# A change to a kernel

A Trainium2 kernel in Tile for eight cores. Each change is traced through the code before it is run; then its result is given, and at the end why.

## The inputs

From the reference program:

~~~python
kernel_name = 'mk_conv_preact_d1_conv_nchw384_9683d1'
_drawn_inputs = setup_float32
def setup_float32(seed: int = 0):
    np.random.seed(seed)
    _w = jnp.asarray
    def _rec_inputs():
        import jax
        import jax.numpy as jnp
        _gk = jax.random.key(0)
        x = -0.0002221 + 1 * jax.random.normal(jax.random.fold_in(_gk, 1), (16, 384, 64, 64), jnp.float32)
        return x
    x = _rec_inputs()
    def _L0_conv_setup():
        import jax, jax.numpy as jnp
        import numpy as np
        DIM = 384
        HEAD_DIM = 32
        NUM_HEADS = DIM // HEAD_DIM
        DOWN = 2
        EPS = 1e-12
        def conv1x1(x, w, b):
            y = jnp.einsum('oc,bchw->bohw', w, x)
            if b is not None:
                y = y + b[None, :, None, None]
            return y
        key = jax.random.key(0)
        ks = jax.random.split(key, 7)
        s = 1.0 / np.sqrt(DIM)
        x = jax.random.normal(ks[0], (16, DIM, 64, 64), dtype=jnp.float32)
        qk_w = jax.random.normal(ks[1], (2 * DIM, DIM), dtype=jnp.float32) * s
        qk_b = jax.random.normal(ks[2], (2 * DIM,), dtype=jnp.float32) * 0.02
        v_w = jax.random.normal(ks[3], (DIM, DIM), dtype=jnp.float32) * s
        v_b = jax.random.normal(ks[4], (DIM,), dtype=jnp.float32) * 0.02
        proj_w = jax.random.normal(ks[5], (DIM, DIM), dtype=jnp.float32) * s
        proj_b = jax.random.normal(ks[6], (DIM,), dtype=jnp.float32) * 0.02
        temperature = jnp.ones((NUM_HEADS, 1, 1), dtype=jnp.float32)
        return {'x': x, 'qk_w': qk_w, 'qk_b': qk_b, 'v_w': v_w, 'v_b': v_b, 'proj_w': proj_w, 'proj_b': proj_b, 'temperature': temperature}
    _L0_conv_all = _L0_conv_setup()
    _L0_conv_in = {k: v for k, v in _L0_conv_all.items() if k in ('qk_w', 'qk_b', 'v_w', 'v_b', 'proj_w', 'proj_b', 'temperature', )}
    del _L0_conv_all
    return {
        "x": x,
        "L0_conv_qk_w": _L0_conv_in["qk_w"],
        "L0_conv_qk_b": _L0_conv_in["qk_b"],
        "L0_conv_v_w": _L0_conv_in["v_w"],
        "L0_conv_v_b": _L0_conv_in["v_b"],
        "L0_conv_proj_w": _L0_conv_in["proj_w"],
        "L0_conv_proj_b": _L0_conv_in["proj_b"],
        "L0_conv_temperature": _L0_conv_in["temperature"],
    }
def setup_float32(seed=0):
    import zlib
    import numpy as np
    out = dict(_drawn_inputs(seed))
    spreads = {'L0_conv_temperature': (1.0, 0.6)}
    factors = {'L0_conv_qk_w': 36.521, 'L0_conv_qk_b': 64.0, 'L0_conv_v_b': 22.959}
    for name, (base, spread) in spreads.items():
        noise = np.random.default_rng([zlib.crc32(name.encode()), seed]).standard_normal(out[name].shape)
        drawn = base * np.exp(spread * noise) if base else spread * noise
        out[name] = jnp.asarray(drawn.astype(out[name].dtype))
    for name, factor in factors.items():
        out[name] = (out[name] * factor).astype(out[name].dtype)
    return out
def setup_inputs():
    return {k: jnp.asarray(v).astype(jnp.bfloat16) for k, v in setup_float32(0).items()}
~~~

## The kernel

This version passes the check below.

~~~python
from concourse import bass, mybir
from concourse.libnrt import ArmIdentity, PhysicalAddress
from concourse.replica_groups import get_dma_mask_from_physical
BF = mybir.dt.bfloat16
F32 = mybir.dt.float32
ALU = mybir.AluOpType
AF = mybir.ActivationFunctionType
AX = mybir.AxisListType
ET = mybir.EngineType
C = 384
KC = 3
UPX = 1024
NU = 4
NB = 2
NPIX = 4096
NDS = 1024
FLOOR = (1e-12 / 32.0) ** 2
def input_shard_spec():
    return {"x": (("core_a", "core_b", "hbm"), None, None, None)}
def _arm_table():
    table = {}
    for k in range(512):
        arm = ArmIdentity(k, n=512)
        table[(arm.node_id_4, arm.logical)] = arm.pa
    return table
def kernel(tc, ins, outs):
    nc = tc.nc
    out = outs[0]
    x = ins["x"]
    qk_w, qk_b = ins["L0_conv_qk_w"], ins["L0_conv_qk_b"]
    v_w, v_b = ins["L0_conv_v_w"], ins["L0_conv_v_b"]
    p_w, p_b = ins["L0_conv_proj_w"], ins["L0_conv_proj_b"]
    temp = ins["L0_conv_temperature"]
    phys = _arm_table()
    xv = x.rearrange("b (k p) h w -> b p k (h w)", p=128)
    ov = out.rearrange("b (k p) h w -> b p k (h w)", p=128)
    with (
        tc.sbuf_pool(name="persist", bufs=1) as pp,
        tc.sbuf_pool(name="work", bufs=1) as wp,
        tc.sbuf_pool(name="recvp", bufs=1) as rp,
        tc.psum_pool(name="ps", bufs=1) as psp,
        nc.allow_non_contiguous_dma(reason="small vectors"),
    ):
        recv = [
            [rp.tile([128, 2, KC, 512], BF, name=f"recv_{s}_{j}") for j in range(2)]
            for s in range(1, 8)
        ]
        def ps(name, tag, shape=(128, 512), dt=F32):
            return psp.tile(list(shape), dt, name=name, tag=tag, bufs=1)
        with tc.collective(
            replica_groups=[list(range(8))],
            shared_outs=[t[:] for r in recv for t in r],
            sems=16,
        ) as cc:
            arrive = [[cc.sems[2 * (s - 1) + j] for j in range(2)] for s in range(1, 8)]
            credit = cc.sems[14:16]
            pieces = []
            first_tile = pp.tile([128, 2, KC, 256], BF, name="x_first")
            for b in range(NB):
                cuts = [256, 256, 512] if b == 0 else []
                cuts += [UPX] * ((NPIX - sum(cuts)) // UPX)
                px, row = 0, []
                for j, n in enumerate(cuts):
                    h = min(n, 512)
                    if n == 256:
                        t = first_tile[:, j : j + 1]
                    else:
                        t = pp.tile([128, n // h, KC, h], BF, name=f"x_{b}_{j}")[:]
                    row.append((t, px, n))
                    px += n
                pieces.append(row)
            def halves(b):
                out_ = []
                for t, px, n in pieces[b]:
                    h = min(n, 512)
                    out_ += [(t[:, j], px + j * h, h) for j in range(n // h)]
                return out_
            wqk = pp.tile([128, 6, C], BF, name="wqk")
            wv = pp.tile([128, KC, C], BF, name="wv")
            pw = pp.tile([128, KC, C], BF, name="pw")
            bcol = pp.tile([128, 2 * KC], BF, name="bcol")
            vbc = pp.tile([128, KC], BF, name="vbc")
            pbc = pp.tile([128, KC], BF, name="pbc")
            tcol = pp.tile([128, KC], BF, name="tcol")
            def load_x(b):
                for ap, px, n in sorted(halves(b), key=lambda h: (h[2] == 256, h[1])):
                    nc.sync.dma_start(out=ap, in_=xv[b][:, :, px : px + n])
            load_x(0)
            nc.sync.dma_start(out=wqk[:], in_=qk_w.rearrange("(t p) c -> p t c", p=128))
            nc.sync.dma_start(out=bcol[:], in_=qk_b.rearrange("(k p) -> p k", p=128))
            tv = temp.rearrange("(b g) i j -> g (b i j)", g=4)
            for g in range(4):
                nc.sync.dma_start(
                    out=tcol[32 * g : 32 * g + 32, :],
                    in_=tv[g : g + 1, :].broadcast_to([32, KC]),
                )
            nc.sync.dma_start(out=pw[:], in_=p_w.rearrange("(t p) c -> p t c", p=128))
            nc.sync.dma_start(out=wv[:], in_=v_w.rearrange("(t p) c -> p t c", p=128))
            nc.sync.dma_start(out=vbc[:], in_=v_b.rearrange("(k p) -> p k", p=128))
            nc.sync.dma_start(out=pbc[:], in_=p_b.rearrange("(k p) -> p k", p=128))
            load_x(1)
            ident = pp.tile([128, 128], BF, name="ident")
            indt = pp.tile([128, KC, 32], F32, name="indt")
            indTt = pp.tile([128, C], F32, name="indTt")
            gst = [pp.tile([128, 4], F32, name=f"gs{b}") for b in range(NB)]
            first_y = pp.tile([128, 2, KC, 256], BF, name="y_first")
            ones = pp.tile([128, 512], BF, name="ones")
            negs = pp.tile([128, 128], BF, name="negs")
            xT = pp.tile([128, 2 * NU, 400], BF, name="xT")
            adiag = pp.tile([128, KC, 128], BF, name="adiag")
            wqkT = [pp.tile([128, KC, C], BF, name=f"ws{q}") for q in range(2)]
            T01 = [pp.tile([128, KC, 2, 9], F32, name=f"T{b}") for b in range(NB)]
            trow = pp.tile([128, 2 * C], BF, name="trow")
            t2 = pp.tile([128, C], BF, name="t2")
            indb = pp.tile([128, 32], BF, name="indb")
            onesf = pp.tile([128, 1], F32, name="onesf")
            nc.scalar.preload_act_table_set("natural_log_exp_and_others")
            nc.vector.memset(ones[:], 1.0)
            nc.vector.memset(negs[:], -1.0 / NDS)
            for b in range(NB):
                nc.vector.memset(T01[b][:], 0.0)
                nc.vector.memset(gst[b][:], 0.0)
            nc.vector.memset(xT[:, :, C : C + 1], 1.0)
            nc.vector.memset(adiag[:], 0.0)
            nc.vector.memset(trow[:], 0.0)
            nc.vector.memset(t2[:], 0.0)
            nc.vector.memset(onesf[:], 1.0 / (12 * NPIX))
            nc.gpsimd.memset(ident[:], 0.0)
            nc.gpsimd.affine_select(
                out=ident[:], in_=ident[:], compare_op=ALU.not_equal, fill=1.0,
                base=0, pattern=[[-1, 128]], channel_multiplier=1,
            )
            tcs = pp.tile([128, KC], F32, name="tcs")
            def make_indicators():
                nc.gpsimd.memset(indt[:], 1.0 / (12 * NPIX))
                nc.gpsimd.affine_select(
                    out=indt[:], in_=indt[:], compare_op=ALU.is_ge, fill=0.0,
                    base=0, pattern=[[128, KC], [-12, 32]], channel_multiplier=1,
                )
                nc.gpsimd.affine_select(
                    out=indt[:], in_=indt[:], compare_op=ALU.is_ge, fill=0.0,
                    base=11, pattern=[[-128, KC], [12, 32]], channel_multiplier=-1,
                )
                nc.gpsimd.tensor_scalar(indb[:], indt[:, 2, :], 12.0 * NPIX, None, ALU.mult)
            def make_indicators_t():
                nc.gpsimd.memset(indTt[:], 1.0)
                nc.gpsimd.affine_select(
                    out=indTt[:], in_=indTt[:], compare_op=ALU.is_ge, fill=0.0,
                    base=0, pattern=[[1, C]], channel_multiplier=-12,
                )
                nc.gpsimd.affine_select(
                    out=indTt[:], in_=indTt[:], compare_op=ALU.is_ge, fill=0.0,
                    base=11, pattern=[[-1, C]], channel_multiplier=12,
                )
            def warm(n, tag, cols=512):
                t = ps("warm", tag)
                for _ in range(n):
                    nc.tensor.matmul(
                        t[:, 0:cols], lhsT=ones[:, 0:128], rhs=ones[:, 0:cols], start=True, stop=True
                    )
            def copy(eng, out_, in_):
                if eng is nc.scalar:
                    nc.scalar.copy(out_, in_)
                else:
                    eng.tensor_copy(out_, in_)
            def batch(b):
                first = b == 0
                sml = nc.gpsimd if first else nc.vector
                V = nc.vector
                T = T01[b]
                hv = halves(b)
                spans = [[] for _ in range(2 * NU)]
                for ap, px, n in hv:
                    spans[px // 512].append((ap, px % 512, n))
                G = [ps(f"G{k}", f"A{k}") for k in range(KC)]
                srow = ps("srow", "C0")
                rows = [
                    wp.tile([128, KC, 256], BF, name=f"rows{i}", tag="rows", bufs=3)
                    for i in range(2 * NU)
                ]
                tps, sqs = {}, {}
                last = 2 * NU - 1
                if first:
                    sqp = ps("sqp", "D1")
                proc = [*range(1, 2 * NU), 0] if first else [*range(2 * NU)]
                def square(i, k):
                    on_pool = first and k == 2 and i < last
                    on_act = (k < 2 and (i, k) != (4, 1)) or not first
                    tag = "sq" if on_pool else ("junka" if on_act else "junkv")
                    junk = wp.tile([128, 512], BF, name=tag, tag=tag, bufs=2 if on_pool else 1)
                    for j, (ap, off, n) in enumerate(spans[proc[i]]):
                        src, dst = ap[:, k, :], junk[:, off : off + n]
                        acc = T[:, k, 1, i + j : i + j + 1]
                        if on_pool:
                            nc.gpsimd.tensor_tensor(dst, src, src, ALU.mult)
                            sqs[i] = junk
                        elif on_act:
                            nc.scalar.activation(dst, src, AF.Square, accum_out=acc)
                        else:
                            V.scalar_tensor_tensor(
                                out=dst, in0=src, scalar=1.0, in1=src,
                                op0=ALU.mult, op1=ALU.mult, accum_out=acc,
                            )
                def square_sum(i):
                    for j in range(4):
                        nc.tensor.matmul(
                            sqp[:, 0:32], lhsT=sqs[i][:, j * 128 : j * 128 + 128], rhs=indb[:],
                            start=(i == 0 and j == 0), stop=(i == last - 1 and j == 3),
                        )
                def row_add(i):
                    for j, (ap, off, n) in enumerate(spans[proc[i]]):
                        rv = ap.rearrange("p k (r a w) -> p k r a w", a=2, w=64)
                        for k in range(KC):
                            dst = rows[i][:, k, off // 2 : (off + n) // 2].rearrange(
                                "p (r w) -> p r w", w=64
                            )
                            if i < last:
                                V.tensor_tensor(dst, rv[:, k, :, 0], rv[:, k, :, 1], ALU.add)
                            else:
                                V.scalar_tensor_tensor(
                                    out=dst, in0=rv[:, k, :, 0], scalar=1.0, in1=rv[:, k, :, 1],
                                    op0=ALU.mult, op1=ALU.add, accum_out=T[:, k, 0, 1 + j : 2 + j],
                                )
                def transp(i):
                    tp = tps[i] = ps(f"tp{i}", f"B{i % 2}")
                    for k in range(KC):
                        v = rows[i][:, k, :].rearrange("p (w e) -> p e w", e=2)
                        for j in range(2):
                            nc.tensor.matmul(
                                tp[:, k * 128 : (k + 1) * 128], lhsT=v[:, j], rhs=ident[:],
                                start=(j == 0), stop=(j == 1),
                            )
                def gram(i):
                    st, sp = i == 0, i >= 2 * NU - 2
                    skip = i == 2 * NU - 1
                    for k in range(KC):
                        nc.tensor.matmul(
                            G[k][:, k * 128 : C + 1], lhsT=xT[:, i, k * 128 : (k + 1) * 128],
                            rhs=xT[:, i, k * 128 : C + 1], start=st, stop=sp, skip_group_check=skip,
                        )
                    nc.tensor.matmul(
                        srow[:, 0:C], lhsT=negs[:], rhs=xT[:, i, 0:C], start=st, stop=skip
                    )
                wT = [None] * KC
                def w_transpose(k):
                    wT[k] = ps(f"wT{k}", ("B0", "B1", "D0")[k], (128, 2 * C), BF)
                    for o in range(6):
                        nc.tensor.transpose(
                            wT[k][:, o * 128 : (o + 1) * 128], wqk[:, o, k * 128 : (k + 1) * 128], ident[:]
                        )
                for i in range(2 * NU):
                    row_add(i)
                    transp(i)
                    if i == last:
                        copy(V, xT[:, i - 1, 0:C], tps[i - 1][:, 0:C])
                    for k in range(KC):
                        square(i, k)
                    if 0 < i < last:
                        copy(V, xT[:, i - 1, 0:C], tps[i - 1][:, 0:C])
                    if i > 0:
                        if first:
                            square_sum(i - 1)
                        gram(i - 1)
                if first:
                    make_indicators_t()
                    nc.gpsimd.tensor_scalar(tcs[:], tcol[:], float(2**30), None, ALU.mult)
                copy(nc.scalar, xT[:, last, 0:C], tps[last][:, 0:C])
                for k in range(KC):
                    V.tensor_copy(T[:, k, 0, 0:1], G[k][:, C : C + 1])
                if first:
                    sqc = wp.tile([128, 32], F32, name="sqc", tag="sqc", bufs=1)
                    V.tensor_copy(sqc[:], sqp[:, 0:32])
                gram(last)
                gp = ps("gp", "D1")
                for k in range(KC):
                    nc.tensor.matmul(
                        gp[0:32, 0:18], lhsT=indt[:, k, :],
                        rhs=T[:, k].rearrange("p a b -> p (a b)"),
                        start=(k == 0), stop=(k == KC - 1),
                    )
                if first:
                    nc.tensor.matmul(
                        gp[0:32, 17:18], lhsT=sqc[:], rhs=onesf[:], start=False, stop=True,
                        skip_group_check=True,
                    )
                for k in (2, 0, 1):
                    w_transpose(k)
                sc = wp.tile([128, KC], F32, name="sc", tag="sc", bufs=2)
                for k in range(KC):
                    V.tensor_copy(sc[:, k : k + 1], G[k][:, C : C + 1])
                srow_sb = wp.tile([128, C], F32, name="srow_sb", tag="srow_sb")
                nc.scalar.copy(srow_sb[:], srow[:, 0:C])
                gs = gst[b][0:32]
                V.tensor_reduce(gs[:, 0:2], gp[0:32, 0:18].rearrange("p (a b) -> p a b", a=2), AX.X, ALU.add)
                V.scalar_tensor_tensor(
                    out=gs[:, 2:3], in0=gs[:, 0:1], scalar=gs[:, 0:1], in1=gs[:, 1:2],
                    op0=ALU.mult, op1=ALU.subtract,
                )
                V.tensor_scalar(gs[:, 2:3], gs[:, 2:3], 0.0, 1e-5, ALU.min, ALU.subtract)
                nc.scalar.activation(gs[:, 3:4], gs[:, 2:3], AF.Ln, scale=-1.0)
                nc.scalar.activation(gs[:, 1:2], gs[:, 3:4], AF.Exp, scale=-0.5)
                Gc = wp.tile([128, KC, C], BF, name="Gc", tag="Gc", bufs=1)
                for k in range(KC):
                    V.scalar_tensor_tensor(
                        out=Gc[:, k, k * 128 : C], in0=srow_sb[:, k * 128 : C], scalar=sc[:, k : k + 1],
                        in1=G[k][:, k * 128 : C], op0=ALU.mult, op1=ALU.add,
                    )
                if first:
                    warm(3, "C0", 256)
                low = ps("low", "C0", (128, C), BF)
                nc.tensor.transpose(low[:, 0:128], Gc[:, 0, 128:256], ident[:])
                nc.tensor.transpose(low[:, 128:256], Gc[:, 0, 256:384], ident[:])
                bp = ps("bp", "D1")
                for k in range(KC):
                    nc.tensor.matmul(
                        bp[:, 2 * k : 2 * k + 2],
                        lhsT=indTt[:, k * 128 : (k + 1) * 128], rhs=gst[b][:, 0:2],
                        start=True, stop=True,
                    )
                nc.tensor.transpose(low[:, 256:384], Gc[:, 1, 256:384], ident[:])
                nc.scalar.copy(Gc[:, 1, 0:128], low[:, 0:128])
                nc.scalar.copy(Gc[:, 2, 0:256], low[:, 128:384])
                mr = wp.tile([128, KC, 2], F32, name="mr", tag="mr", bufs=2)
                V.tensor_copy(mr[:], bp[:, 0:6].rearrange("p (k t) -> p k t", t=2))
                ws = wqkT
                def w_scale(eng, part, k):
                    src = wT[k][:, part * C : (part + 1) * C]
                    if eng is nc.scalar:
                        nc.scalar.activation(ws[part][:, k, :], src, AF.Copy, scale=mr[:, k, 1:2])
                    else:
                        V.tensor_scalar(ws[part][:, k, :], src, mr[:, k, 1:2], None, ALU.mult)
                uf = wp.tile([128, KC], F32, name="uf", tag="uf", bufs=2)
                ub = wp.tile([128, KC], BF, name="ub", tag="ub", bufs=2)
                sml.tensor_scalar(uf[:], sc[:], 1.0 / NPIX, None, ALU.mult)
                V.tensor_tensor(ub[:], uf[:], mr[:, :, 0], ALU.subtract)
                w_scale(nc.scalar, 1, 0)
                w_scale(V, 1, 1)
                w_scale(nc.scalar, 1, 2)
                w_scale(V, 0, 1)
                w_scale(V, 0, 0)
                w_scale(nc.scalar, 0, 2)
                nm = wp.tile([128, KC, 2], BF, name="nm", tag="nm", bufs=2)
                nf = wp.tile([128, KC], F32, name="nf", tag="nf", bufs=2)
                sml.tensor_scalar(nf[:], mr[:, :, 0], -1.0, None, ALU.mult)
                sml.tensor_copy(nm[:, :, 0], nf[:])
                sml.tensor_tensor(nm[:, :, 1], nf[:], nm[:, :, 0], ALU.subtract)
                H = [wp.tile([128, KC, C], BF, name=f"H{p}", tag=f"H{p}", bufs=1) for p in range(2)]
                E = [wp.tile([128, KC, C], BF, name=f"E{p}", tag=f"E{p}", bufs=1) for p in range(2)]
                hp = [None, None]
                def h_one(part, k, c):
                    nc.tensor.matmul(
                        hp[part][c][:, 0:C], lhsT=Gc[:, k, c * 128 : (c + 1) * 128],
                        rhs=ws[part][:, k, :], start=(k == 0), stop=(k == KC - 1),
                    )
                def h_col(part, c):
                    for k in range(KC):
                        h_one(part, k, c)
                def h_mm(part, tags):
                    hp[part] = [ps(f"H{part}{c}", tags[c]) for c in range(KC)]
                    for k in range(KC):
                        for c in range(KC):
                            h_one(part, k, c)
                def h_evac(part, c, eng):
                    if eng is nc.scalar:
                        nc.scalar.activation(H[part][:, c, :], hp[part][c][:, 0:C], AF.Copy, scale=1.0 / 16384)
                    else:
                        V.tensor_scalar(H[part][:, c, :], hp[part][c][:, 0:C], 1.0 / 16384, None, ALU.mult)
                def e_mul(part, c):
                    V.tensor_tensor(E[part][:, c, :], H[part][:, c, :], ws[part][:, c, :], ALU.mult)
                h_mm(1, ("A0", "A1", "A2"))
                tp = ps("tcol", "D1")
                for j in range(2 * KC):
                    part, d = divmod(j, KC)
                    for k in range(KC):
                        nc.tensor.matmul(
                            tp[:, j : j + 1], lhsT=ws[part][:, k, d * 128 : (d + 1) * 128],
                            rhs=ub[:, k : k + 1], start=(k == 0), stop=(k == KC - 1),
                        )
                tc_b = wp.tile([128, 2 * KC], BF, name="tc_b", tag="tc_b", bufs=1)
                tq2 = wp.tile([128, KC], F32, name="tq2", tag="tq2", bufs=1)
                V.tensor_tensor(tc_b[:], tp[:, 0 : 2 * KC], bcol[:], ALU.add)
                for c in range(KC):
                    h_evac(1, c, nc.scalar)
                    e_mul(1, c)
                hp[0] = [ps(f"H0{c}", ("B0", "B1", "D0")[c]) for c in range(KC)]
                h_col(0, 0)
                trp = [None, None]
                for part in (1, 0):
                    trp[part] = ps(f"trow{part}", ("C0", "D1")[part])
                    for d in range(KC):
                        j = part * KC + d
                        nc.tensor.matmul(
                            trp[part][0:1, d * 128 : (d + 1) * 128], lhsT=tc_b[:, j : j + 1], rhs=ident[:],
                            start=True, stop=True,
                        )
                h_col(0, 1)
                h_col(0, 2)
                nc.scalar.copy(trow[0:1, C : 2 * C], trp[1][0:1, 0:C])
                V.tensor_tensor(t2[0:1, :], trow[0:1, C : 2 * C], trow[0:1, C : 2 * C], ALU.mult)
                V.tensor_tensor(tq2[:], tc_b[:, 0:KC], tc_b[:, 0:KC], ALU.mult)
                h_evac(0, 0, nc.scalar)
                e_mul(0, 0)
                h_evac(0, 1, nc.scalar)
                e_mul(0, 1)
                h_evac(0, 2, nc.scalar)
                e_mul(0, 2)
                nc.scalar.copy(trow[0:1, 0:C], trp[0][0:1, 0:C])
                nn = ps("nn", "C0")
                t2k = t2[:].rearrange("p (d g e) -> p d g e", d=KC, g=4)
                for g in range(4):
                    gsl = slice(32 * g, 32 * g + 32)
                    for k in range(KC):
                        ev = E[1][:, k, :].rearrange("p (d g e) -> p d g e", d=KC, g=4)
                        nc.tensor.matmul(
                            nn[gsl, 0:96], lhsT=ones[:, 0:32], rhs=ev[:, :, g], start=(k == 0), stop=False,
                        )
                    nc.tensor.matmul(
                        nn[gsl, 0:96], lhsT=ones[:, 0:32], rhs=t2k[:, :, g], start=False, stop=True,
                    )
                for d in range(KC):
                    for k in range(KC):
                        nc.tensor.matmul(
                            nn[:, 96 + d : 97 + d], lhsT=E[0][:, k, d * 128 : (d + 1) * 128],
                            rhs=ones[:, 0:1], start=(k == 0), stop=(k == KC - 1),
                        )
                S = ps("S", "D1")
                for g in range(4):
                    gsl = slice(32 * g, 32 * g + 32)
                    for d in range(KC):
                        hs = slice(d * 128 + 32 * g, d * 128 + 32 * g + 32)
                        for k in range(KC):
                            nc.tensor.matmul(
                                S[gsl, 32 * d : 32 * d + 32], lhsT=ws[0][:, k, hs],
                                rhs=H[1][:, k, hs], start=(k == 0), stop=False,
                            )
                        nc.tensor.matmul(
                            S[gsl, 32 * d : 32 * d + 32], lhsT=trow[:, hs],
                            rhs=trow[:, C + hs.start : C + hs.stop], start=False, stop=True,
                        )
                pTp = [ps(f"pT{k}", f"A{k}", (128, C), BF) for k in range(KC)]
                for k in range(KC):
                    for o in range(KC):
                        nc.tensor.transpose(
                            pTp[k][:, o * 128 : (o + 1) * 128], pw[:, o, k * 128 : (k + 1) * 128], ident[:]
                        )
                if first:
                    warm(6, "B0", 512)
                nrm = wp.tile([128, 99], F32, name="nrm", tag="nrm", bufs=1)
                V.tensor_scalar(nrm[:, 0:96], nn[:, 0:96], FLOOR, None, ALU.max)
                V.tensor_tensor(nrm[:, 96:99], nn[:, 96:99], tq2[:], ALU.add)
                V.tensor_scalar(nrm[:, 96:99], nrm[:, 96:99], FLOOR, None, ALU.max)
                nc.scalar.activation(nrm[:], nrm[:], AF.Ln, scale=float(2**30))
                nc.scalar.activation(nrm[:], nrm[:], AF.Exp, scale=-0.5)
                L = wp.tile([128, KC, 32], F32, name="L", tag="L", bufs=1)
                rq = wp.tile([128, KC], F32, name="rq", tag="rq", bufs=1)
                def bc(t):
                    return t[:].unsqueeze(2).broadcast_to([128, KC, 32])
                def flat(t):
                    return t[:].rearrange("p d e -> p (d e)")
                V.tensor_tensor(rq[:], tcs[:], nrm[:, 96:99], ALU.mult)
                V.tensor_tensor(flat(L), S[:, 0:96], nrm[:, 0:96], ALU.mult)
                V.tensor_tensor(L[:], L[:], bc(rq), ALU.mult)
                mx = wp.tile([128, KC], F32, name="mx", tag="mx", bufs=1)
                V.tensor_reduce(mx[:], L[:], AX.X, ALU.max)
                V.tensor_tensor(L[:], L[:], bc(mx), ALU.subtract)
                nc.scalar.activation(L[:], L[:], AF.Exp)
                for g in range(4):
                    gsl = slice(32 * g, 32 * g + 32)
                    copy(nc.scalar if g >= 2 or not first else nc.gpsimd, adiag[gsl, :, gsl], L[gsl])
                sm = wp.tile([128, KC], F32, name="sm", tag="sm", bufs=1)
                V.tensor_reduce(sm[:], L[:], AX.X, ALU.add)
                rs = wp.tile([128, KC], F32, name="rs", tag="rs", bufs=1)
                V.reciprocal(rs[:], sm[:])
                pTs = wp.tile([128, KC, C], BF, name="pTs", tag="pTs", bufs=1)
                for e in range(KC):
                    if e == 1:
                        nc.scalar.activation(pTs[:, e, :], pTp[e][:], AF.Copy, scale=rs[:, e : e + 1])
                    else:
                        V.tensor_scalar(pTs[:, e, :], pTp[e][:], rs[:, e : e + 1], None, ALU.mult)
                PA = wp.tile([128, KC, C], BF, name="PA", tag="PA", bufs=1)
                pap = [ps(f"PA{e}", ("B0", "B1", "D0")[e]) for e in range(KC)]
                for e in range(KC):
                    nc.tensor.matmul(pap[e][:, 0:C], lhsT=adiag[:, e, :], rhs=pTs[:, e, :], start=True, stop=True)
                copy(nc.scalar, PA[:, 0, :], pap[0][:, 0:C])
                copy(V, PA[:, 1, :], pap[1][:, 0:C])
                copy(nc.scalar, PA[:, 2, :], pap[2][:, 0:C])
                weff = wp.tile([128, KC, C], BF, name="weff", tag="weff", bufs=1)
                wep = [ps(f"We{c}", ("A0", "A1", "A2")[c]) for c in range(KC)]
                for c in range(KC):
                    for e in range(KC):
                        nc.tensor.matmul(
                            wep[c][:, 0:C], lhsT=wv[:, e, c * 128 : (c + 1) * 128], rhs=PA[:, e, :],
                            start=(e == 0), stop=(e == KC - 1),
                        )
                def w_evac(eng, c, lo, hi):
                    if eng is nc.scalar:
                        nc.scalar.activation(weff[:, c, lo:hi], wep[c][:, lo:hi], AF.Copy, scale=mr[:, c, 1:2])
                    else:
                        V.tensor_scalar(weff[:, c, lo:hi], wep[c][:, lo:hi], mr[:, c, 1:2], None, ALU.mult)
                w_evac(V, 0, 0, C)
                w_evac(nc.scalar, 1, 0, C)
                w_evac(V, 2, 0, C)
                bps = ps("bps", "C0")
                for o in range(KC):
                    osl = slice(o * 128, (o + 1) * 128)
                    for e in range(KC):
                        nc.tensor.matmul(
                            bps[:, o : o + 1], lhsT=PA[:, e, osl], rhs=vbc[:, e : e + 1],
                            start=(e == 0), stop=(e == KC - 1),
                        )
                for o in range(KC):
                    for c in range(KC):
                        nc.tensor.matmul(
                            bps[:, 4 + 2 * o : 6 + 2 * o], lhsT=weff[:, c, o * 128 : (o + 1) * 128],
                            rhs=nm[:, c, :], start=(c == 0), stop=(c == KC - 1),
                        )
                bo = wp.tile([128, KC], F32, name="bo", tag="bo", bufs=2)
                V.tensor_tensor(bo[:], bps[:, 0:KC], pbc[:], ALU.add)
                for j in range(2):
                    V.tensor_tensor(
                        bo[:], bo[:], bps[:, 4:10].rearrange("p (o j) -> p o j", j=2)[:, :, j], ALU.add
                    )
                for j, (ap, px, n) in enumerate(hv):
                    tags = (("B0", "B1", "D0"), ("A0", "A1", "A2"))[j % 2]
                    pt = [ps(f"o{o}", tags[o]) for o in range(KC)]
                    order = [(c, o) for c in range(KC) for o in range(KC)]
                    res = ap
                    if n == 256:
                        order = [(c, o) for o, c in order]
                        res = first_y[:, j]
                    for c, o in order:
                            nc.tensor.matmul(
                                pt[o][:, 0:n], lhsT=weff[:, c, o * 128 : (o + 1) * 128],
                                rhs=ap[:, c, :], start=(c == 0), stop=(c == KC - 1),
                            )
                    for o in range(KC):
                        V.scalar_tensor_tensor(
                            out=res[:, o, :], in0=pt[o][:, 0:n], scalar=bo[:, o : o + 1],
                            in1=ap[:, o, :], op0=ALU.add, op1=ALU.add,
                        )
            with tc.manual_schedule(engines={ET.PE, ET.Activation, ET.DVE, ET.Pool}):
                warm(6, "D1")
                make_indicators()
                batch(0)
                batch(1)
            rounds = [
                (b, first_y[:, px // 256 : px // 256 + 1] if n == 256 else t, px, n)
                for b in range(NB) for t, px, n in pieces[b]
            ]
            nr = len(rounds)
            with tc.manual_schedule(engines={ET.SP, ET.Pool}):
                for arm in tc.SwitchCoreId([ET.Pool, ET.SP]):
                    r = arm.logical % 8
                    base = arm.logical - r
                    if r == 0:
                        cc.wait_entry_barrier(synchronizes=[t[:] for q in recv for t in q])
                        def store(i, px, n, src):
                            h = min(n, 512)
                            for j in range(n // h):
                                lo = px + j * h
                                nc.sync.dma_start(out=ov[i][:, :, lo : lo + h], in_=src[:, j])
                        def own(k):
                            b, t, px, n = rounds[k]
                            store(b, px, n, t)
                        def landing(s, k):
                            n = rounds[k][3]
                            h = min(n, 512)
                            flat = recv[s - 1][k % 2][:].rearrange("p h k w -> p (h k w)")
                            return flat[:, 0 : KC * n].rearrange("p (h k w) -> p h k w", k=KC, w=h)
                        own(0)
                        own(1)
                        pending = []
                        def give_credit():
                            k, s = pending.pop(0)
                            peer = phys[(arm.node_id_4, base + s)]
                            mask = get_dma_mask_from_physical(arm.pa.phys, peer.phys)
                            cc.remote_sem_update(
                                credit[k % 2], pid=peer.pnc, routing_id=peer.rid,
                                dma_engine_mask=mask & -mask, release=[recv[s - 1][k % 2][:]],
                            )
                        for k, (b, t, px, n) in enumerate(rounds):
                            if k >= 2:
                                own(k)
                            for s in range(1, 8):
                                peer = phys[(arm.node_id_4, base + s)]
                                slot = recv[s - 1][k % 2]
                                n_in = get_dma_mask_from_physical(peer.phys, arm.pa.phys).bit_count()
                                cc.wait_inc(arrive[s - 1][k % 2], n_in, acquire=[slot[:]])
                                store(2 * s + b, px, n, landing(s, k))
                                if k + 2 < nr:
                                    pending.append((k, s))
                                if len(pending) > 3 or (pending and k + 2 >= nr):
                                    give_credit()
                        while pending:
                            give_credit()
                    else:
                        root = phys[(arm.node_id_4, base)]
                        mask = get_dma_mask_from_physical(arm.pa.phys, root.phys)
                        for k, (b, t, px, n) in enumerate(rounds):
                            if k >= 2:
                                cc.wait_inc(credit[k % 2], 1, acquire=[], block_collective=True)
                            cc.remote_dma(
                                recv[r - 1][k % 2][:].rearrange("p h k w -> p (h k w)")[:, 0 : KC * n],
                                t.rearrange("p h k w -> p (h k w)"),
                                remote_sem=arrive[r - 1][k % 2],
                                pid=root.pnc, routing_id=root.rid, dma_engine_mask=mask,
                            )
~~~

## The check

Each version is built for the chip and then run in the instruction-level simulator with its race detector on. The run must end, and the outputs must be finite and agree with the reference within bounds. A version can fail by a data race, a semaphore race, a deadlock, NaN or inf, wrong values, a read of memory that it has not written, or a refusal by the build. The simulator fills memory that was never written with NaN and refuses most reads of bytes that still belong to an earlier tile. Tile gives a tile its slot at its first write; tiles of one tag take their slots in the order in which the code first writes them, while other ready work may be reordered; a deadlock over slots is found when the kernel is built.

## Change 1, to the kernel above

~~~diff
--- before.py
+++ after.py
@@ -142,6 +142,7 @@
                     base=11, pattern=[[-128, KC], [12, 32]], channel_multiplier=-1,
                 )
                 nc.gpsimd.tensor_scalar(indb[:], indt[:, 2, :], 12.0 * NPIX, None, ALU.mult)
+            pbf = pp.tile([128, KC], F32, name="pbf")
             def make_indicators_t():
                 nc.gpsimd.memset(indTt[:], 1.0)
                 nc.gpsimd.affine_select(
@@ -264,6 +265,7 @@
                 if first:
                     make_indicators_t()
                     nc.gpsimd.tensor_scalar(tcs[:], tcol[:], float(2**30), None, ALU.mult)
+                    nc.gpsimd.tensor_copy(pbf[:], pbc[:])
                 copy(nc.scalar, xT[:, last, 0:C], tps[last][:, 0:C])
                 for k in range(KC):
                     V.tensor_copy(T[:, k, 0, 0:1], G[k][:, C : C + 1])
@@ -305,11 +307,6 @@
                         out=Gc[:, k, k * 128 : C], in0=srow_sb[:, k * 128 : C], scalar=sc[:, k : k + 1],
                         in1=G[k][:, k * 128 : C], op0=ALU.mult, op1=ALU.add,
                     )
-                if first:
-                    warm(3, "C0", 256)
-                low = ps("low", "C0", (128, C), BF)
-                nc.tensor.transpose(low[:, 0:128], Gc[:, 0, 128:256], ident[:])
-                nc.tensor.transpose(low[:, 128:256], Gc[:, 0, 256:384], ident[:])
                 bp = ps("bp", "D1")
                 for k in range(KC):
                     nc.tensor.matmul(
@@ -317,6 +314,9 @@
                         lhsT=indTt[:, k * 128 : (k + 1) * 128], rhs=gst[b][:, 0:2],
                         start=True, stop=True,
                     )
+                low = ps("low", "C0", (128, C), BF)
+                nc.tensor.transpose(low[:, 0:128], Gc[:, 0, 128:256], ident[:])
+                nc.tensor.transpose(low[:, 128:256], Gc[:, 0, 256:384], ident[:])
                 nc.tensor.transpose(low[:, 256:384], Gc[:, 1, 256:384], ident[:])
                 nc.scalar.copy(Gc[:, 1, 0:128], low[:, 0:128])
                 nc.scalar.copy(Gc[:, 2, 0:256], low[:, 128:384])
@@ -335,10 +335,22 @@
                 V.tensor_tensor(ub[:], uf[:], mr[:, :, 0], ALU.subtract)
                 w_scale(nc.scalar, 1, 0)
                 w_scale(V, 1, 1)
-                w_scale(nc.scalar, 1, 2)
+                w_scale(V, 1, 2)
                 w_scale(V, 0, 1)
-                w_scale(V, 0, 0)
-                w_scale(nc.scalar, 0, 2)
+                w_scale(nc.scalar, 0, 0)
+                w_scale(V, 0, 2)
+                if first:
+                    wvp = [ps("wvT0", "D1", (128, 2 * C), BF), ps("wvT1", "C0", (128, C), BF)]
+                    wvs = wp.tile([128, KC, C], BF, name="wvs", tag="wvs", bufs=1)
+                    wvsrc = [wvp[0][:, 0:C], wvp[0][:, C : 2 * C], wvp[1][:, 0:C]]
+                    for c in range(KC):
+                        for e in range(KC):
+                            nc.tensor.transpose(
+                                wvsrc[c][:, e * 128 : (e + 1) * 128], wv[:, e, c * 128 : (c + 1) * 128], ident[:]
+                            )
+                    for c in range(2):
+                        V.tensor_scalar(wvs[:, c, :], wvsrc[c], mr[:, c, 1:2], None, ALU.mult)
+                    nc.scalar.activation(wvs[:, 2, :], wvsrc[2], AF.Copy, scale=mr[:, 2, 1:2])
                 nm = wp.tile([128, KC, 2], BF, name="nm", tag="nm", bufs=2)
                 nf = wp.tile([128, KC], F32, name="nf", tag="nf", bufs=2)
                 sml.tensor_scalar(nf[:], mr[:, :, 0], -1.0, None, ALU.mult)
@@ -386,7 +398,7 @@
                 h_col(0, 0)
                 trp = [None, None]
                 for part in (1, 0):
-                    trp[part] = ps(f"trow{part}", ("C0", "D1")[part])
+                    trp[part] = ps(f"trow{part}", ("A0", "A1")[part])
                     for d in range(KC):
                         j = part * KC + d
                         nc.tensor.matmul(
@@ -396,15 +408,17 @@
                 h_col(0, 1)
                 h_col(0, 2)
                 nc.scalar.copy(trow[0:1, C : 2 * C], trp[1][0:1, 0:C])
+                nc.scalar.copy(trow[0:1, 0:C], trp[0][0:1, 0:C])
                 V.tensor_tensor(t2[0:1, :], trow[0:1, C : 2 * C], trow[0:1, C : 2 * C], ALU.mult)
                 V.tensor_tensor(tq2[:], tc_b[:, 0:KC], tc_b[:, 0:KC], ALU.mult)
                 h_evac(0, 0, nc.scalar)
                 e_mul(0, 0)
                 h_evac(0, 1, nc.scalar)
                 e_mul(0, 1)
-                h_evac(0, 2, nc.scalar)
-                e_mul(0, 2)
-                nc.scalar.copy(trow[0:1, 0:C], trp[0][0:1, 0:C])
+                V.scalar_tensor_tensor(
+                    out=E[0][:, 2, :], in0=hp[0][2][:, 0:C], scalar=1.0 / 16384, in1=ws[0][:, 2, :],
+                    op0=ALU.mult, op1=ALU.mult,
+                )
                 nn = ps("nn", "C0")
                 t2k = t2[:].rearrange("p (d g e) -> p d g e", d=KC, g=4)
                 for g in range(4):
@@ -444,22 +458,53 @@
                             pTp[k][:, o * 128 : (o + 1) * 128], pw[:, o, k * 128 : (k + 1) * 128], ident[:]
                         )
                 if first:
-                    warm(6, "B0", 512)
+                    bvp = ps("bvp", "C0")
+                    for e in range(KC):
+                        for c in range(KC):
+                            nc.tensor.matmul(
+                                bvp[:, 2 * e : 2 * e + 2], lhsT=wvs[:, c, e * 128 : (e + 1) * 128],
+                                rhs=nm[:, c, :], start=(c == 0), stop=(c == KC - 1),
+                            )
+                    vfirst = wp.tile([128, 2, KC, 256], BF, name="vfirst", tag="vfirst", bufs=1)
+                    vp = []
+                    for q in range(2):
+                        for e in range(KC):
+                            t = ps(f"v{q}{e}", ("B0", "B1", "D0")[e])
+                            vp.append(t)
+                            for c in range(KC):
+                                nc.tensor.matmul(
+                                    t[:, 0:256], lhsT=wvs[:, c, e * 128 : (e + 1) * 128],
+                                    rhs=first_tile[:, q, c, :], start=(c == 0), stop=(c == KC - 1),
+                                )
                 nrm = wp.tile([128, 99], F32, name="nrm", tag="nrm", bufs=1)
                 V.tensor_scalar(nrm[:, 0:96], nn[:, 0:96], FLOOR, None, ALU.max)
                 V.tensor_tensor(nrm[:, 96:99], nn[:, 96:99], tq2[:], ALU.add)
                 V.tensor_scalar(nrm[:, 96:99], nrm[:, 96:99], FLOOR, None, ALU.max)
-                nc.scalar.activation(nrm[:], nrm[:], AF.Ln, scale=float(2**30))
-                nc.scalar.activation(nrm[:], nrm[:], AF.Exp, scale=-0.5)
+                for lo, hi in ((0, 96), (96, 99)):
+                    nc.scalar.activation(nrm[:, lo:hi], nrm[:, lo:hi], AF.Ln, scale=float(2**30))
+                    nc.scalar.activation(nrm[:, lo:hi], nrm[:, lo:hi], AF.Exp, scale=-0.5)
                 L = wp.tile([128, KC, 32], F32, name="L", tag="L", bufs=1)
                 rq = wp.tile([128, KC], F32, name="rq", tag="rq", bufs=1)
                 def bc(t):
                     return t[:].unsqueeze(2).broadcast_to([128, KC, 32])
                 def flat(t):
                     return t[:].rearrange("p d e -> p (d e)")
+                V.tensor_tensor(flat(L), S[:, 0:96], nrm[:, 0:96], ALU.mult)
                 V.tensor_tensor(rq[:], tcs[:], nrm[:, 96:99], ALU.mult)
-                V.tensor_tensor(flat(L), S[:, 0:96], nrm[:, 0:96], ALU.mult)
                 V.tensor_tensor(L[:], L[:], bc(rq), ALU.mult)
+                if first:
+                    bv = wp.tile([128, KC], F32, name="bv", tag="bv", bufs=1)
+                    for j in range(2):
+                        V.tensor_tensor(
+                            bv[:], vbc[:] if j == 0 else bv[:],
+                            bvp[:, 0:6].rearrange("p (e j) -> p e j", j=2)[:, :, j], ALU.add,
+                        )
+                    def v_evac(q):
+                        for e in range(KC):
+                            nc.scalar.activation(
+                                vfirst[:, q, e, :], vp[q * KC + e][:, 0:256], AF.Identity, bias=bv[:, e : e + 1]
+                            )
+                    v_evac(0)
                 mx = wp.tile([128, KC], F32, name="mx", tag="mx", bufs=1)
                 V.tensor_reduce(mx[:], L[:], AX.X, ALU.max)
                 V.tensor_tensor(L[:], L[:], bc(mx), ALU.subtract)
@@ -484,6 +529,20 @@
                 copy(nc.scalar, PA[:, 0, :], pap[0][:, 0:C])
                 copy(V, PA[:, 1, :], pap[1][:, 0:C])
                 copy(nc.scalar, PA[:, 2, :], pap[2][:, 0:C])
+                if first:
+                    v_evac(1)
+                    for q in range(2):
+                        pt = [ps(f"y{q}{o}", ("B0", "B1", "D0")[o]) for o in range(KC)]
+                        for o in range(KC):
+                            for e in range(KC):
+                                nc.tensor.matmul(
+                                    pt[o][:, 0:256], lhsT=PA[:, e, o * 128 : (o + 1) * 128],
+                                    rhs=vfirst[:, q, e, :], start=(e == 0), stop=(e == KC - 1),
+                                )
+                            V.scalar_tensor_tensor(
+                                out=first_y[:, q, o, :], in0=pt[o][:, 0:256], scalar=pbf[:, o : o + 1],
+                                in1=first_tile[:, q, o, :], op0=ALU.add, op1=ALU.add,
+                            )
                 weff = wp.tile([128, KC, C], BF, name="weff", tag="weff", bufs=1)
                 wep = [ps(f"We{c}", ("A0", "A1", "A2")[c]) for c in range(KC)]
                 for c in range(KC):
@@ -521,21 +580,19 @@
                         bo[:], bo[:], bps[:, 4:10].rearrange("p (o j) -> p o j", j=2)[:, :, j], ALU.add
                     )
                 for j, (ap, px, n) in enumerate(hv):
+                    if n == 256:
+                        continue
                     tags = (("B0", "B1", "D0"), ("A0", "A1", "A2"))[j % 2]
                     pt = [ps(f"o{o}", tags[o]) for o in range(KC)]
-                    order = [(c, o) for c in range(KC) for o in range(KC)]
-                    res = ap
-                    if n == 256:
-                        order = [(c, o) for o, c in order]
-                        res = first_y[:, j]
-                    for c, o in order:
+                    for c in range(KC):
+                        for o in range(KC):
                             nc.tensor.matmul(
                                 pt[o][:, 0:n], lhsT=weff[:, c, o * 128 : (o + 1) * 128],
                                 rhs=ap[:, c, :], start=(c == 0), stop=(c == KC - 1),
                             )
                     for o in range(KC):
                         V.scalar_tensor_tensor(
-                            out=res[:, o, :], in0=pt[o][:, 0:n], scalar=bo[:, o : o + 1],
+                            out=ap[:, o, :], in0=pt[o][:, 0:n], scalar=bo[:, o : o + 1],
                             in1=ap[:, o, :], op0=ALU.add, op1=ALU.add,
                         )
             with tc.manual_schedule(engines={ET.PE, ET.Activation, ET.DVE, ET.Pool}):
~~~

### Trace

Step 1. Hunks in order.
- New F32 persistent tile `pbf` [128,3].
- Pool writes `pbf` from `pbc` after `tcs`.
- `warm(3, "C0", 256)` goes; `bp` (D1) is now written before `low` (C0).
- The `w_scale` calls swap engines. For the first batch, `wvT0` (D1) and `wvT1` (C0) take nine transposes of `wv`, evacuated to `wvs` with the scale `mr[:, c, 1:2]`.
- `trow1`/`trow0` move from D1/C0 to A1/A0.
- The `trow[0:1, 0:C]` copy moves up; `E[0][:, 2, :]` is made by one DVE instruction from PSUM.
- `warm(6, "B0", 512)` goes. `bvp` (C0) and six tiles `v{q}{e}` (B0, B1, D0, used twice) are added.
- The Ln/Exp pair is split by columns; `bv` and `v_evac(0)` come in before `mx`.
- `v_evac(1)` and the tiles `y{q}{o}` (B0, B1, D0) come after the PA copies.
- The final loop skips n == 256.

Step 2. `pbf`. The Pool copy reads `pbc`, loaded by a DMA that Tile tracks, with BF in and F32 out, both in SBUF. The [128,1] F32 slice later serves as a pointer scalar. `pbf` is written in batch 0 before its only reader, so every byte has a writer.

Step 3. `bp` before `low`. Does PE wait on something behind itself? `bp` needs `gp` (D1) released by the `tensor_reduce` on DVE, and `gst`, finished by the ACT Exp. Both depend only on the earlier `gp` matmuls. `low` needs `srow` released by `nc.scalar.copy(srow_sb...)` and `Gc` from DVE. No cycle forms.

Step 4. `w_scale`. The readers of wT0 are two ACT calls; those of wT1 and wT2 are four DVE calls. Between them the pairs (1,0), (1,1), (1,2), (0,1), (0,0), (0,2) are all six still covered. B0, B1 and D0 are released before `hp[0]` needs them.

Step 5. `wvT`. wvT0 is 768 x 2 = 1536 bytes and wvT1 is 768 bytes, each inside a 2 KiB bank. Each transpose is BF to BF, 128 even columns. `wvsrc[c][:, e*128...]` receives the transpose of `wv[:, e, c-slice]`, so partitions are input channel c and columns are output e, the layout that `lhsT=wvs[:, c, e*128...]` wants. D1 waits for the DVE copy into `mr`, C0 for the two ACT copies from `low`; each precedes the evacuations on its own engine. Next on D1 is `tcol`, which waits for the DVE reads of wvT0, and these come before `tc_b` on DVE. No cycle.

Step 6. `trow`. `("A0", "A1")[part]` gives A1 for part 1 and A0 for part 0. They follow `hp[1][1]` and `hp[1][0]`, read by `h_evac(1, c, nc.scalar)` before the trow copies in ACT's order. `nn` then follows wvT1 (or `low` in batch 1) on C0; S follows `tcol` on D1. `pTp` on A0/A1 waits for the ACT trow copies, which are placed before `h_evac(0, 0)`. All are satisfiable.

Step 7. `E[0][:, 2, :]`. It has one PSUM input (`hp[0][2]`) and one SBUF input, and the product is (h/16384)*ws as before. `H[0][:, 2]` has no writer now; is it read? `e_mul(0, 2)` is gone and S reads only `H[1]`. Nothing that is read is left unwritten.

Step 8. `bvp` on C0. It waits for the release of `nn`, whose DVE readers are the first two `nrm` instructions. They need `nn` and `tq2` only. `nm` is written by Pool in batch 0 from `mr`, earlier in the code. Fine.

Step 9. The v tiles. PE order is v00(B0), v01(B1), v02(D0), v10(B0), v11(B1), v12(D0). v00 follows H00 on B0, whose reader `h_evac(0, 0)` is earlier on ACT. v02 follows H02 on D0, whose reader is the DVE instruction of step 7. v10 needs v00 released, that is `v_evac(0)` on ACT. That instruction needs `bv`, from DVE after `L[:]`, and `L` needs S and the ACT Ln/Exp. All these depend on PE work before v10, so PE gets through v10, v11 and v12.

Step 10. Who releases v10? Its only reader is `v_evac(1)`. Next on PE after v12 come the `pap` matmuls. Their tags are unchanged: `pap = [ps(f"PA{e}", ("B0", "B1", "D0")[e]) for e in range(KC)]`. With `bufs=1` in `ps`, PA0's first write waits until v10 (B0) has been released, hence until `v_evac(1)` has read `vp[3]`. Where does `v_evac(1)` sit on ACT? The order is:
- `copy(nc.scalar, PA[:, 0, :], pap[0][:, 0:C])`
- `copy(nc.scalar, PA[:, 2, :], pap[2][:, 0:C])`
- then, under `if first:`, `v_evac(1)`.

The ACT copy of PA0 needs the PA0 matmul. The PA0 matmul needs B0. B0 needs `v_evac(1)`, e = 0. That sits behind the ACT copy of PA0. The chain closes on itself.

Step 11. Can another order break it? The block is `tc.manual_schedule(engines={ET.PE, ET.Activation, ET.DVE, ET.Pool})`, so ACT keeps the written order; the Trainium skill's PSUM page also gives ScalarE a strict FIFO queue. Is there a second slot? `psp.tile(..., tag=tag, bufs=1)` gives none, and eight tags (A0-A2, B0, B1, C0, D0, D1) take all eight banks. D0 holds v12 against PA2 in the same way. B1 holds v11 against PA1, whose DVE reader is also stuck. The cycle is there on every schedule.

Step 12. The y tiles. y00 on B0 would follow PA0, read by ACT, and y10 follows y00, read by DVE right after its matmuls; these alone would be fine. In values, PA^T(v + bv) + pbf + x equals the old weff form, with `bv` = v_b plus wvs times both parts of `nm`. The final loop keeps j from `enumerate`, so its tags still alternate.

Step 13. Space. New SBUF is wvs 2304, vfirst 3072, and `bv` and `pbf` small. The large users are x 49152, recv 86016, roughly 30 KB of other persistent tiles and 35 KB of work tiles, so about 200 KB against 208 KiB usable, more than 5 KiB clear. No refusal is expected there.

Step 14. Weighing. Operands, layouts, values and space hold up. The one fault is the slot cycle on B0 (and D0, B1) between the v1x tiles and the PA tiles, and it is certain in batch 0. The forecast is that the build finds a deadlock over slots before any value is computed.

Verdict before the run: it deadlocks (chance of passing: 3 in 100).

### Result

The version deadlocked.

~~~text
concourse.bass_interp.DeadlockException: Deadlock detected!
Tile PA0_754 (needed by I-757, InstMatmult from kernel.py::528) is waiting for a slot of tag 'B0' of pool 'ps' (bufs=1); all of that tag's slots are held by v10_706.
If the tiles on a line above must be live at the same time, raise bufs= for their tag or give some of them another tag.
Core 0, ins I-758, InstMatmult from kernel.py::528 deadlocked waiting for instruction I-757, InstMatmult from kernel.py::528 to start in instruction I-758
Core 0, ins I-759, InstMatmult from kernel.py::528 deadlocked waiting for instruction I-758, InstMatmult from kernel.py::528 to start in instruction I-759
Core 0, ins I-760, InstTensorCopy from kernel.py::164 deadlocked waiting for instruction I-757, InstMatmult from kernel.py::528 to complete in instruction I-760
Core 0, ins I-761, InstTensorCopy from kernel.py::166 deadlocked waiting for instruction I-758, InstMatmult from kernel.py::528 to complete in instruction I-761
Core 0, ins I-762, InstTensorCopy from kernel.py::164 deadlocked waiting for instruction I-759, InstMatmult from kernel.py::528 to complete in instruction I-762
Core 0, ins I-762, InstTensorCopy from kernel.py::164 deadlocked waiting for instruction I-760, InstTensorCopy from kernel.py::164 to start in instruction I-762
Core 0, ins I-763, InstActivation from kernel.py::504 deadlocked waiting for instruction I-762, InstTensorCopy from kernel.py::164 to start in instruction I-763
Core 0, ins I-764, InstActivation from kernel.py::504 deadlocked waiting for instruction I-763, InstActivation from kernel.py::504 to start in instruction I-764
Core 0, ins I-765, InstActivation from kernel.py::504 deadlocked waiting for instruction I-764, InstActivation from kernel.py::504 to start in instruction I-765
Core 0, ins I-769, InstMatmult from kernel.py::538 deadlocked waiting for instruction I-760, InstTensorCopy from 
~~~

## Trying a fix

Step 10 found this: I-757 is the first PA0 matmul, refused B0 by v10_706; I-760 and I-762 are the ACT copies, and I-763 to I-765 are `v_evac(1)` queued behind them. The added `v_evac(1)` must precede those copies on ACT. The message is cut at I-769.

~~~diff
--- before.py
+++ after.py
@@ -523,4 +523,6 @@
                     else:
                         V.tensor_scalar(pTs[:, e, :], pTp[e][:], rs[:, e : e + 1], None, ALU.mult)
+                if first:
+                    v_evac(1)
                 PA = wp.tile([128, KC, C], BF, name="PA", tag="PA", bufs=1)
                 pap = [ps(f"PA{e}", ("B0", "B1", "D0")[e]) for e in range(KC)]
@@ -531,5 +533,4 @@
                 copy(nc.scalar, PA[:, 2, :], pap[2][:, 0:C])
                 if first:
-                    v_evac(1)
                     for q in range(2):
                         pt = [ps(f"y{q}{o}", ("B0", "B1", "D0")[o]) for o in range(KC)]
~~~

`v_evac(1)` now needs only `bv` and the v1x matmuls, which PE runs before PA0 once `v_evac(0)` frees the slots. B0, B1 and D0 then pass from v to PA to y without a cycle. No tile or byte is added. The remaining risk is a fault hidden behind the deadlock, in the rounding of the factored first tiles or in later slots; the recount of both finds none. Chance of passing: 89 in 100.

The patched version passed the check.

The run confirms that the moved `v_evac(1)` cures the deadlock, with values and space within the check; the patched version was not run on a chip. The same move mends B1 and D0. It keeps every addition of the change; on ACT the `PA0` and `PA2` copies now stand behind the three activations of `v_evac(1)`.

## Why change 1 failed

The rule that decides comes from the code: `ps` gives each PSUM tag `bufs=1`, so the next tile's first write waits for the last use of the tile before it, and `tc.manual_schedule` keeps each engine's written order. Before the change, B0 went from `H00` to the `warm` tile, which has no reader, and B1 and D0 from `H01` and `H02`, whose readers stand on ACT ahead of the PA copies.

On a chip. The build stops while the instructions are being ordered, so no program exists and nothing reaches a chip.

The trace in hindsight. The forecast was right, and step 10 decided it. Step 11 closed the ways out, with `bufs=1`, eight tags in use and a kept order, and named B1 and D0 as held too; the message neither names nor contradicts that. Step 9 correctly cleared `v10` behind `v_evac(0)`, which left the later wait. The failing run does not test the value argument of step 12, since the build stopped first. The patched version's pass supports it and the space sum of step 13, as it keeps those lines and buffers.

To carry over. When a change adds PSUM tiles on single-slot tags between existing tiles, check that each new tile's last reader stands, on its own in-order engine, before any instruction that needs the next tile of that tag, directly or through another engine's order.
